# A change to a kernel

A Trainium2 kernel in raw Bass. Each change is traced through the code before it is run; then its result is given, and at the end why.

## The inputs

The reference program's inputs, by name, type and shape:

~~~text
x: float32 [8, 112, 256]
ctx_768: float32 [8, 375, 192]
g_xattn: float32 [1]
g_ffn: float32 [1]
L0_xattn_Wq: float32 [256, 256]
L0_xattn_bq: float32 [256]
L0_xattn_Wk: float32 [192, 256]
L0_xattn_bk: float32 [256]
L0_xattn_Wv: float32 [192, 256]
L0_xattn_bv: float32 [256]
L0_xattn_Wo: float32 [256, 256]
L0_xattn_bo: float32 [256]
L0_ffn_wg: float32 [256, 8]
L0_ffn_W: float32 [8, 256, 256]
L0_ffn_b: float32 [8, 256]
~~~

## The kernel

This version passes the check below. Parts that the changes do not touch are left out, as marked.

~~~python
from contextlib import ExitStack
import concourse.bass as bass
from concourse import mybir
F32 = mybir.dt.float32
BF16 = mybir.dt.bfloat16
I32 = mybir.dt.int32
ALU = mybir.AluOpType
ACT = mybir.ActivationFunctionType
AX = mybir.AxisListType
B, NQ, D = 8, 112, 256
NK, DC = 375, 192
H, HD = 16, 16
E, CAP = 8, 112
SLOTS = E * CAP
EPS = 1e-5
SCALE = HD ** -0.5
KC = DC // 2
CHUNKS = [(0, 128), (128, 128), (256, NK - 256)]
NCH = len(CHUNKS)
G = H // 4
UNITS = G * NCH
QC = NK
KQ = NK + NQ
K_PART = (0, 0, 0, 1, 1, 2)
Q_PART = (0, 1, 2, 0, 1, 0)
PROD = HD * len(K_PART)
FAR = 4096
RING = 3
AT_K1, AT_Q1, AT_REST1 = 1, 2, 3
FIRST_HEADS = 1
AT_V2, AT_V2E = (7, 8), 9
AT_MAXT = 10
AT_ROUTE = 3
EARLY = 3
LAST = B - 1
ROW = 2 * D + 2
X1, GATE, TOKEN = D, 2 * D, 2 * D + 1
def heads_of(unit):
    at = 2 * (unit - FIRST_HEADS)
    return range(max(at, 0), min(at + 2, H))
def build(nc, x, ctxT, gx, gf, wq, bq, wk, wv, wo, bo, wg, wT, be, out):
    slots = nc.dram_tensor("slots", (SLOTS, ROW), F32).ap()
    out_rows = out.rearrange("b n d -> (b n) d")
    with ExitStack() as stack:
        def sb(name, shape, dt=F32):
            return stack.enter_context(nc.sbuf_tensor(name, shape, dt))
        def sem(name):
            return stack.enter_context(nc.semaphore(name))
        wq_sb = sb("wq_sb", [128, 2, D])
        bq_sb = sb("bq_sb", [1, D])
        wk_sb = sb("wk_sb", [128, 2, D])
        wv_sb = sb("wv_sb", [128, 2, D])
# ... lines 53 to 61 left out
        ones_row = sb("ones_row", [1, NQ])
        k_pad = sb("k_pad", [128, NK], BF16)
        half = sb("half", [NQ, B])
        before = sb("before", [NQ, NQ], BF16)
# ... lines 66 to 69 left out
        ctx_sb = sb("ctx_sb", [128, RING, 2, NK])
        st1 = sb("st1", [NQ, B, 6])
        mv1 = sb("mv1", [NQ, B, 2])
        ve1 = sb("ve1", [NQ, B])
        rs1 = sb("rs1", [NQ, B])
        xn = sb("xn", [NQ, B, D])
        xnT = sb("xnT", [128, B, 2, NQ])
        parts = sb("parts", [128, RING, 3, 2, KQ], BF16)
        rest = sb("rest", [128, 2, KQ])
        k6 = sb("k6", [128, RING, H, NK], BF16)
        q6 = sb("q6", [128, RING, H, NQ], BF16)
        v_sb = sb("v_sb", [128, RING, NCH, H, 32])
# ... lines 82 to 110 left out
        sc = [stack.enter_context(nc.psum_tensor(f"sc{i}", [128, 512], F32)) for i in range(2)]
        stp = [stack.enter_context(nc.psum_tensor(f"stp{i}", [128, 512], F32)) for i in range(2)]
        pj = [stack.enter_context(nc.psum_tensor(f"pj{i}", [128, 512], F32)) for i in range(2)]
        pv = stack.enter_context(nc.psum_tensor("pv", [128, 512], F32))
        misc = stack.enter_context(nc.psum_tensor("misc", [128, 512], F32))
        s_x = sem("first_x_loaded")
        s_xrest = sem("x_rest_loaded")
        s_gate = sem("gates_loaded")
        s_tanh = sem("tanh_ready")
        s_wk = sem("wk_loaded")
        s_wqv = sem("wq_wv_loaded")
        s_wo = sem("wo_loaded")
        s_bo = sem("bo_loaded")
        s_tbo = sem("bo_times_tanh_ready")
        s_xbo = sem("bo_added_to_x")
        s_ident = sem("identity_ready")
        s_kpad = sem("k_pad_ready")
# ... lines 128 to 134 left out
        s_xnT = sem("xnT_in_psum")
        s_xnTe = sem("xnT_ready")
        s_kq = sem("kq_in_psum")
        s_hi = sem("kq_hi_ready")
        s_rest = sem("kq_rest_ready")
        s_mid = sem("kq_mid_ready")
        s_parts = sem("kq_parts_ready")
        s_lo = sem("rest_used")
        s_first = sem("first_kq_read")
        s_k6 = sem("kq_rows_laid")
        s_v = sem("v_in_psum")
        s_ve = sem("v_ready")
        s_sc = sem("scores_in_psum")
        s_max = sem("max_taken")
        s_mT = sem("maxT_in_psum")
        s_mh = sem("max_hi_ready")
        s_mp = sem("max_parts_ready")
# ... lines 152 to 186 left out
            def __init__(self):
                self.n = {}
            def __call__(self, s, more=1):
                had = self.n.get(s.name, (s, 0))[1]
                self.n[s.name] = (s, had + more)
                return had + more
        def settle(eng, seen):
            eng.drain()
            for s, n in seen.n.values():
                eng.sem_inc(s, -n)
            seen.n = {}
        def turns(eng, seen, step):
            for t in range(2):
                step(t, t)
            settle(eng, seen)
            with eng.Fori(0, (B - 2) // RING) as i:
                for k in range(RING):
                    step(2 + k, 2 + k + RING * i)
                settle(eng, seen)
            for t in range(B, B + 2):
                step(t, t)
        def front(t):
            return t < B
        def maxima(t):
            return 1 <= t <= B
        def attention(t):
            return t >= 2
        block = stack.enter_context(nc.Block())
        @block.sync
        def _(sp):
            seen = Seen()
            ctx_b = ctxT.rearrange("c p b n -> p b c n")
            sp.dma_start(wk_sb[:, :, :], wk.rearrange("c p n -> p c n")).then_inc(s_wk, 16)
            sp.dma_start(ctx_sb[0:KC, 0, :, :], ctx_b[:, 0, :, :]).then_inc(s_ctx, 16)
            sp.dma_start(wq_sb[:, :, :], wq.rearrange("c p n -> p c n")).then_inc(s_wqv, 16)
            sp.dma_start(bq_sb[:, :], bq).then_inc(s_wqv, 16)
            sp.dma_start(x_sb[:, 1:B, :], x.rearrange("b p d -> p b d")[:, 1:B, :])\
              .then_inc(s_xrest, 16)
            sp.dma_start(wv_sb[:, :, :], wv.rearrange("c p n -> p c n")).then_inc(s_wqv, 16)
            sp.dma_start(ctx_sb[0:KC, 1, :, :], ctx_b[:, 1, :, :]).then_inc(s_ctx1, 16)
            def step(t, tb):
                if front(t):
                    if t > 1:
                        sp.dma_start(ctx_sb[0:KC, t % RING, :, :],
                                     ctx_b[:, bass.ds(tb, 1), :, :]).then_inc(s_ctx, 16)
                    for part in range(3):
                        sp.wait_ge(s_parts, seen(s_parts))
                        for j in range(len(K_PART)):
                            at = slice(HD * j, HD * (j + 1))
                            if K_PART[j] == part:
                                sp.dma_start(k6[at, t % RING, :, :],
                                             parts[:, t % RING, part, :, 0:NK]).then_inc(s_k6, 16)
                            if Q_PART[j] == part:
                                sp.dma_start(q6[at, t % RING, :, :],
                                             parts[:, t % RING, part, :, QC:KQ]).then_inc(s_k6, 16)
                if t == B:
                    sp.wait_ge(s_empty, seen(s_empty))
                    sp.dma_start(slots.rearrange("(e c) d -> c e d", e=E), xin[:, :, :])\
                      .then_inc(s_cleared, 16)
            turns(sp, seen, step)
            out_v = out.rearrange("b n d -> n b d")
            for lo, hi in ((0, LAST), (LAST, B)):
                sp.wait_ge(s_x1, seen(s_x1))
                sp.dma_start(out_v[:, lo:hi, :], rows[:, lo:hi, X1:X1 + D]).then_inc(s_outx, 16)
            sp.wait_ge(s_scat, seen(s_scat, 16 * B))
            for e in range(E):
                sp.dma_start(xin[:, e, :], slots[e * CAP:(e + 1) * CAP, :]).then_inc(s_xin[e], 16)
        @block.tensor
        def _(pe):
            seen = Seen()
            pe.wait_ge(s_ident, seen(s_ident, 3))
            def turn_xn(lo, hi, bank):
                for b in range(lo, hi):
                    pe.wait_ge(s_xn, seen(s_xn))
                    for c in range(2):
                        at = (2 * (b - lo) + c) * NQ
                        mm = pe.transpose(bank[:, at:at + NQ], xn[:, b, c * 128:(c + 1) * 128],
                                          ident[0:NQ, 0:NQ])
                mm.then_inc(s_xnT, 1)
            def project_k(t, m):
                if m == 0:
                    ctx = s_ctx1 if t == 1 else s_ctx
                    pe.wait_ge(ctx, seen(ctx, 16))
                    if t > 0:
                        pe.wait_ge(s_ve, seen(s_ve, 2))
                    if t == 1:
                        pe.wait_ge(s_first, seen(s_first))
                for c in range(2):
                    pe.matmul(pj[m][:, 0:NK], wk_sb[:, c, m * 128:(m + 1) * 128],
                              ctx_sb[:, t % RING, c, :], start=(c == 0), stop=(c == 1))
            def project_q(t, tb, m):
                cols = slice(m * 128, (m + 1) * 128)
                if t == 0 and m == 0:
                    turn_xn(0, 1, misc)
                    pe.wait_ge(s_wqv, seen(s_wqv, 48))
                    pe.wait_ge(s_xnTe, seen(s_xnTe))
                for c in range(2):
                    pe.matmul(pj[m][:, QC:KQ], wq_sb[:, c, cols], xnT[:, bass.ds(tb, 1), c, :],
                              start=(c == 0), stop=False)
                pe.matmul(pj[m][:, QC:KQ], bq_sb[:, cols], ones_row[:, :],
                          start=False, stop=True).then_inc(s_kq, 1)
            def project_v(t, n, c):
                bank = (stp if t == 0 else pj)[n // 2]
                k0, kn = CHUNKS[n]
                at = (n % 2) * D
                mm = pe.matmul(bank[0:kn, at:at + D], ctx_sb[:, t % RING, c, k0:k0 + kn],
                               wv_sb[:, c, :], start=(c == 0), stop=(c == 1))
                if n > 0 and c == 1:
                    mm.then_inc(s_v, 1)
            def scores(b3, h):
                pe.wait_ge(s_max, seen(s_max))
                pe.matmul(sc[h % 2][0:NQ, 0:NK], q6[0:PROD, b3, h, :], k6[0:PROD, b3, h, :],
                          start=True, stop=True).then_inc(s_sc, 1)
            def scores_T(b3, n):
                g, c = divmod(n, NCH)
                k0, kn = CHUNKS[c]
                for j in range(4):
                    h = 4 * g + j
                    mm = pe.matmul(stp[n % 2][0:kn, j * NQ:(j + 1) * NQ],
                                   k6[:, b3, h, k0:k0 + kn], q6[:, b3, h, :], start=True, stop=True)
                mm.then_inc(s_st, 1)
            def probs_v(b3, n):
                g, c = divmod(n, NCH)
                kn = CHUNKS[c][1]
                pe.wait_ge(s_p, seen(s_p))
                for j in range(4):
                    mm = pe.matmul(pv[32 * j:32 * j + 32, g * NQ:(g + 1) * NQ],
                                   v_sb[0:kn, b3, c, 4 * g + j, :],
                                   prob[0:kn, n % 2, j * NQ:(j + 1) * NQ],
                                   start=(c == 0), stop=(c == NCH - 1), tile_position=(0, 32 * j))
                if n == UNITS - 1:
                    mm.then_inc(s_pv, 1)
            def turn_xn2(b):
                pe.wait_ge(s_xn2, seen(s_xn2))
                for c in range(2):
                    mm = pe.transpose(sc[b % 2][:, c * NQ:(c + 1) * NQ],
                                      rows[:, b, c * 128:(c + 1) * 128], ident[0:NQ, 0:NQ])
                mm.then_inc(s_x2T, 1)
            def logits(b):
                pe.wait_ge(s_x2Te, seen(s_x2Te))
                for c in range(2):
                    mm = pe.matmul(pj[0][0:NQ, b * E:(b + 1) * E], x2T[:, b, c, :], wg_sb[:, c, :],
                                   start=(c == 0), stop=(c == 1))
                if b >= LAST - 1:
                    mm.then_inc(s_lg, 1)
            def places(lo, hi):
                pe.wait_ge(s_mask, seen(s_mask))
                for b in range(hi - 1):
                    at = max(lo, b + 1)
                    pe.matmul(pj[1][0:NQ, (at - lo) * E:(hi - lo) * E], every[:, :],
                              maskb[:, b:b + 1, :].to_broadcast([NQ, hi - at, E]),
                              start=(b == 0), stop=False, skip_group_check=True)
                pe.matmul(pj[1][0:NQ, 0:(hi - lo) * E], before[:, :], maskb[:, lo:hi, :],
                          start=False, stop=True, skip_group_check=True).then_inc(s_place, 1)
            def step(t, tb):
                if t == B:
                    pe.wait_ge(s_ve, seen(s_ve, 2))
                if t == B + 1:
                    pe.wait_ge(s_wg, seen(s_wg, 16))
                    pe.wait_ge(s_tri, seen(s_tri, 2))
                for n in range(UNITS):
                    if front(t) and n == 0:
                        project_k(t, 0)
                        project_q(t, tb, 0)
                    if attention(t):
                        if n == 0:
                            pe.wait_ge(s_mrow, seen(s_mrow, 48))
                        scores_T((t - 2) % RING, n)
                    if maxima(t):
                        if n == FIRST_HEADS:
                            pe.wait_ge(s_k6, seen(s_k6, 16 * 2 * len(K_PART)))
                        for h in heads_of(n):
                            scores((t - 1) % RING, h)
                    if front(t) and n == AT_K1:
                        project_k(t, 1)
                    if front(t) and n == AT_Q1:
                        project_q(t, tb, 1)
                    if 0 < t < B and n in AT_V2:
                        project_v(t, 2, AT_V2.index(n))
                    if maxima(t) and n == AT_MAXT:
                        pe.wait_ge(s_max, seen(s_max, 0) + 2)
                        pe.transpose(misc[0:H, 0:NQ], nmax[:, :], ident[0:NQ, 0:NQ])\
                          .then_inc(s_mT, 1)
                    if attention(t) and n > 0:
                        probs_v((t - 2) % RING, n - 1)
                    if t == B + 1 and AT_ROUTE <= n < AT_ROUTE + LAST:
                        turn_xn2(n - AT_ROUTE)
                    if t == B + 1 and AT_ROUTE < n <= AT_ROUTE + LAST:
                        logits(n - AT_ROUTE - 1)
                if attention(t):
                    probs_v((t - 2) % RING, UNITS - 1)
                if front(t):
                    for n in ((2, 0, 1) if t == 0 else (0, 1)):
                        for c in range(2):
                            project_v(t, n, c)
                if t == 0:
                    turn_xn(1, 3, sc[0])
                    turn_xn(3, 5, sc[1])
                    turn_xn(5, 7, misc)
                    pe.wait_ge(s_xnTe, seen(s_xnTe))
                    turn_xn(7, 8, sc[0])
                    pe.wait_ge(s_xnTe, seen(s_xnTe, 3))
                if t == 0:
                    pe.wait_ge(s_ident, seen(s_ident))
                if t == 1:
                    pe.wait_ge(s_wo, seen(s_wo, 16))
                    pe.wait_ge(s_pad, seen(s_pad, 17))
                    pe.wait_ge(s_vones, seen(s_vones))
                if t == B + 1:
                    places(0, LAST)
# ... lines 397 to 408 left out
            def product(e):
                pe.wait_ge(s_xinTe, seen(s_xinTe))
                if e >= len(banks):
                    pe.wait_ge(s_yb, e - len(banks) + 1)
                for c in range(2):
                    mm = pe.matmul(banks[e % len(banks)][0:CAP, 0:D], xinT[:, e, c, :],
                                   wT_sb[:, e, c, :], start=(c == 0), stop=(c == 1))
                mm.then_inc(s_y, 1)
# ... lines 417 to 427 left out
        def _(act):
            seen = Seen()
            act.dma_start(x_sb[:, 0, :], x[0, :, :]).then_inc(s_x, 16)
            for n, g in enumerate((gx, gf)):
                act.dma_start(gate_sb[:, n:n + 1], g.partition_broadcast(NQ)).then_inc(s_gate, 16)
            act.dma_start(bo_sb[:, :], bo.partition_broadcast(NQ)).then_inc(s_bo, 16)
            act.dma_start(wo_sb[:, :, :], wo).then_inc(s_wo, 16)
            act.wait_ge(s_kpad, seen(s_kpad))
            act.dma_start(k6[PROD:128, :, :, :].rearrange("p r h n -> p (r h) n"),
                          k_pad[PROD:128, :].unsqueeze(1).to_broadcast([128 - PROD, RING * H, NK]))\
               .then_inc(s_pad, 16)
            act.wait_ge(s_gate, seen(s_gate, 32))
            nc.scalar.activation(tanh_sb[:, :], gate_sb[:, :], ACT.Tanh).then_inc(s_tanh, 1)
            def leave(dst, src, signal):
                nc.scalar.activation(dst, src, ACT.Copy).then_inc(signal, 1)
            def leave_hi(t, m):
                act.wait_ge(s_kq, seen(s_kq))
                leave(parts[:, t % RING, 0, m, :], pj[m][:, 0:KQ], s_hi)
            def copy_mid(t, m):
                act.wait_ge(s_rest, seen(s_rest))
                if m == 1:
                    act.sem_inc(s_parts, 1)
                leave(parts[:, t % RING, 1, m, :], rest[:, m, :], s_mid)
            def leave_v2(t):
                act.wait_ge(s_v, seen(s_v))
                kn = CHUNKS[2][1]
                leave(v_sb[0:kn, t % RING, 2, :, 0:HD],
                      (stp if t == 0 else pj)[1][0:kn, 0:D].rearrange("p (h d) -> p h d", h=H), s_ve)
            def step(t, tb):
                for n in range(UNITS):
                    if t == 0 and n == 0:
                        act.wait_ge(s_xnT, seen(s_xnT))
                        leave(xnT[:, 0, :, :].rearrange("p c n -> p (c n)"), misc[:, 0:2 * NQ], s_xnTe)
                    if front(t) and n == 0:
                        leave_hi(t, 0)
                    if attention(t):
                        act.wait_ge(s_st, seen(s_st))
                        kn = CHUNKS[n % NCH][1]
                        nc.scalar.activation(prob[0:kn, n % 2, :], stp[n % 2][0:kn, 0:4 * NQ],
                                             ACT.Exp, scale=SCALE).then_inc(s_p, 1)
                    if front(t) and n == 0:
                        copy_mid(t, 0)
                    if front(t) and n == AT_Q1:
                        leave_hi(t, 1)
                    if front(t) and n == AT_REST1:
                        copy_mid(t, 1)
                    if 0 < t < B and n == AT_V2E:
                        leave_v2(t)
                    if maxima(t) and n == AT_MAXT:
                        act.wait_ge(s_mT, seen(s_mT))
                        leave(mparts[:, 0, :], misc[0:H, 0:NQ], s_mh)
                    if t == B + 1 and AT_ROUTE <= n < AT_ROUTE + LAST:
                        b = n - AT_ROUTE
                        act.wait_ge(s_x2T, seen(s_x2T))
                        leave(x2T[:, b, :, :].rearrange("p c n -> p (c n)"), sc[b % 2][:, 0:2 * NQ],
                              s_x2Te)
                if maxima(t):
                    act.wait_ge(s_mp, seen(s_mp))
                    for j in range(3):
                        act.dma_start(q6[PROD + j:PROD + j + 1, (t - 1) % RING, :, :],
                                      mparts[:, j, :]).then_inc(s_mrow, 16)
                if front(t):
                    if t == 0:
                        leave_v2(t)
                    act.wait_ge(s_v, seen(s_v))
                    leave(v_sb[:, t % RING, 0:2, :, 0:HD],
                          (stp if t == 0 else pj)[0][:, :].rearrange("p (c h d) -> p c h d", c=2, h=H),
                          s_ve)
                if t == 0:
                    for lo, hi, bank in ((1, 3, sc[0]), (3, 5, sc[1]), (5, 7, misc), (7, 8, sc[0])):
                        act.wait_ge(s_xnT, seen(s_xnT))
                        leave(xnT[:, lo:hi, :, :].rearrange("p b c n -> p (b c n)"),
                              bank[:, 0:2 * (hi - lo) * NQ], s_xnTe)
                if t == B:
                    act.dma_start(wg_sb[:, :, :], wg.rearrange("c p e -> p c e")).then_inc(s_wg, 16)
                    act.dma_start(wT_sb[:, :, :, :], wT.rearrange("e c p f -> p e c f"))\
                       .then_inc(s_wT, 16)
                    act.dma_start(be_sb[:, :, :], be.partition_broadcast(NQ)).then_inc(s_be, 16)
            def router_exp(lo, hi):
                act.wait_ge(s_shift, seen(s_shift))
                nc.scalar.activation(expd[:, lo:hi, :], shifted[:, lo:hi, :], ACT.Exp)\
                    .then_inc(s_exp, 1)
            turns(act, seen, step)
            router_exp(0, LAST)
            act.wait_ge(s_x2T, seen(s_x2T))
            leave(x2T[:, LAST, :, :].rearrange("p c n -> p (c n)"), sc[LAST % 2][:, 0:2 * NQ], s_x2Te)
            router_exp(LAST, B)
            for e in range(E):
                act.wait_ge(s_xinT, seen(s_xinT))
                leave(xinT[:, e, :, :].rearrange("p c n -> p (c n)"), sc[e % 2][:, 0:2 * CAP], s_xinTe)
        @block.vector
        def _(dve):
            seen = Seen()
            def link(ins):
                ins.then_inc(s_chain, 1)
                dve.wait_ge(s_chain, seen(s_chain))
            def statistics(lo, hi):
                for b in range(lo, hi):
                    link(nc.vector.bn_stats(st1[:, b, :], x_sb[:, b, :]))
                for b in range(lo, hi):
                    ins = nc.vector.bn_aggr(mv1[:, b, :], st1[:, b, :])
                ins.then_inc(s_stat, 1)
            def normalise(lo, hi):
                dve.wait_ge(s_rstd, seen(s_rstd))
                for b in range(lo, hi):
                    nc.vector.tensor_scalar(xn[:, b, :], x_sb[:, b, :], mv1[:, b, 0:1], rs1[:, b:b + 1],
                                            ALU.subtract, ALU.mult).then_inc(s_xn, 1)
            def route(lo, hi):
                lg = pj[0][0:NQ, lo * E:hi * E].rearrange("p (b e) -> p b e", e=E)
                each = [NQ, hi - lo, E]
                dve.wait_ge(s_lg, seen(s_lg))
                link(nc.vector.tensor_reduce(lmax[:, lo:hi], lg, axis=AX.X, op=ALU.max))
                top = lmax[:, lo:hi].unsqueeze(2).to_broadcast(each)
# ... lines 541 to 549 left out
            def assign(lo, hi):
                dve.wait_ge(s_place, seen(s_place))
                before_me = pj[1][0:NQ, 0:(hi - lo) * E].rearrange("p (b e) -> p b e", e=E)
                link(nc.vector.tensor_tensor(own[:, lo:hi, :], before_me, maskb[:, lo:hi, :], ALU.mult))
# ... lines 554 to 558 left out
                link(nc.vector.scalar_tensor_tensor(slot2[:, lo:hi], kept[:, lo:hi], -float(FAR),
                                                    slotf[:, lo:hi], ALU.mult, ALU.add))
                dve.wait_ge(s_exp, seen(s_exp))
                link(nc.vector.tensor_reduce(esum[:, lo:hi], expd[:, lo:hi, :], axis=AX.X, op=ALU.add))
                link(nc.vector.reciprocal(esum[:, lo:hi], esum[:, lo:hi]))
# ... lines 564 to 567 left out
            def statistics_2(lo, hi):
                for b in range(lo, hi):
                    ins = nc.vector.bn_aggr(mv2[:, b, :], st2[:, b, :])
                ins.then_inc(s_stat, 1)
            def normalise_2(lo, hi):
                dve.wait_ge(s_rstd, seen(s_rstd))
                for b in range(lo, hi):
                    nc.vector.tensor_scalar(rows[:, b, 0:D], rows[:, b, X1:X1 + D], mv2[:, b, 0:1],
                                            rs2[:, b:b + 1], ALU.subtract, ALU.mult).then_inc(s_xn2, 1)
            nc.vector.memset(ctx_sb[KC:128, 0, :, :], 1.0).then_inc(s_ident, 1)
            nc.vector.memset(ones_row[:, :], 1.0).then_inc(s_ident, 1)
            dve.sem_inc(s_max, 2)
            dve.wait_ge(s_x, seen(s_x, 16))
            statistics(0, 1)
            normalise(0, 1)
            def step(t, tb):
                if t == B + 1:
                    dve.drain().then_inc(s_x1, 1)
                    statistics_2(0, LAST)
                    normalise_2(0, LAST)
                for n in range(UNITS):
                    if maxima(t):
                        for h in heads_of(n):
                            dve.wait_ge(s_sc, seen(s_sc))
                            nc.vector.tensor_reduce(nmax[:, h:h + 1], sc[h % 2][0:NQ, 0:NK], axis=AX.X,
                                                    op=ALU.max, negate=True).then_inc(s_max, 1)
                    if t == 0 and n == 0:
                        dve.wait_ge(s_xrest, seen(s_xrest, 16))
                        statistics(1, B)
                    for m in range(2):
                        if front(t) and n == (0, AT_Q1)[m]:
                            dve.wait_ge(s_hi, seen(s_hi))
                            if t > 0 and m == 0:
                                dve.wait_ge(s_lo, seen(s_lo))
                            nc.vector.tensor_tensor(rest[:, m, :], pj[m][:, 0:KQ],
                                                    parts[:, t % RING, 0, m, :], ALU.subtract)\
                                .then_inc(s_rest, 1)
                    if t == 0 and n == 0:
                        normalise(1, B)
                    if maxima(t) and n == AT_MAXT:
                        dve.wait_ge(s_mh, seen(s_mh))
                        link(nc.vector.tensor_tensor(mrest[:, :], misc[0:H, 0:NQ], mparts[:, 0, :],
                                                     ALU.subtract))
                        link(nc.vector.tensor_copy(mparts[:, 1, :], mrest[:, :]))
                        nc.vector.tensor_tensor(mparts[:, 2, :], mrest[:, :], mparts[:, 1, :],
                                                ALU.subtract).then_inc(s_mp, 1)
                if t == 0:
                    dve.drain().then_inc(s_first, 1)
                    dve.wait_ge(s_tanh, seen(s_tanh))
                    dve.wait_ge(s_bo, seen(s_bo, 16))
                    nc.vector.tensor_scalar(tbo[:, :], bo_sb[:, :], tanh_sb[:, 0:1], None, ALU.mult)\
                        .then_inc(s_tbo, 1)
                if t == 1:
                    dve.wait_ge(s_xbo, seen(s_xbo))
                    dve.wait_ge(s_eno, seen(s_eno))
                if t == B + 1:
                    route(0, LAST)
                if attention(t):
                    dve.wait_ge(s_pv, seen(s_pv))
                    blocks = NQ * G // 32
                    turned = pvT[:, :].rearrange("p (k i) -> p k i", i=32)
# ... lines 629 to 639 left out
                if attention(t):
                    dve.wait_ge(s_op, seen(s_op))
                    tok = bass.ds(tb - 2, 1)
                    link(nc.vector.scalar_tensor_tensor(rows[:, tok, X1:X1 + D], misc[0:NQ, 0:D],
# ... lines 644 to 647 left out
            statistics_2(LAST, B)
            dve.drain().then_inc(s_x1, 1)
            normalise_2(LAST, B)
            route(LAST, B)
            assign(LAST, B)
            dve.wait_ge(s_be, seen(s_be, 16))
            banks = (pj[0], pj[1], stp[0], stp[1])
            for e in range(E):
                dve.wait_ge(s_y, seen(s_y))
                nc.vector.tensor_tensor(yb[:, e, :], banks[e % 4][0:CAP, 0:D], be_sb[:, e, :], ALU.add)\
                    .then_inc(s_yb, 1)
# ... lines 659 to 663 left out
        def _(pool):
            seen = Seen()
            def link(ins):
                ins.then_inc(s_pchain, 1)
                pool.wait_ge(s_pchain, seen(s_pchain))
            def rstd(ve, mv, rs, lo, hi):
                pool.wait_ge(s_stat, seen(s_stat))
                link(nc.gpsimd.tensor_scalar(ve[:, lo:hi], mv[:, lo:hi, 1], EPS, None, ALU.add))
                nc.gpsimd.tensor_tensor(rs[:, lo:hi], ve[:, lo:hi], half[:, lo:hi], ALU.pow)\
                    .then_inc(s_rstd, 1)
            def scatter(lo, hi):
                for b in range(lo, hi):
                    nc.gpsimd.indirect_dma_start(
                        slots, bass.IndirectOffsetOnAxis(ap=slot[:, b:b + 1], axis=0), rows[:, b, :],
                        None, bounds_check=SLOTS - 1, oob_is_err=False).then_inc(s_scat, 16)
            link(nc.gpsimd.memset(ident[:, :], 0.0))
            nc.gpsimd.affine_select(out=ident[:, :], in_=ident[:, :], compare_op=ALU.not_equal,
                                    fill=1.0, base=0, pattern=[[-1, 128]],
                                    channel_multiplier=1).then_inc(s_ident, 1)
            link(nc.gpsimd.memset(half[:, :], -0.5))
            link(nc.gpsimd.memset(k_pad[PROD:128, :], 0.0))
# ... lines 685 to 687 left out
            pool.drain()
            nc.gpsimd.memset(ctx_sb[KC:128, 1:RING, :, :], 1.0).then_inc(s_ident, 1)
            nc.gpsimd.memset(q6[PROD:128, :, :, :].bitcast(F32), 0.0).then_inc(s_pad, 1)
            pool.drain()
            def constants():
                nc.gpsimd.memset(v_sb[:, :, :, :, HD:32], 1.0).then_inc(s_vones, 1)
                link(nc.gpsimd.memset(xin[:, :, :], 0.0))
                nc.gpsimd.iota(xin[:, :, TOKEN].bitcast(I32), pattern=[[0, E]], base=FAR,
# ... lines 696 to 701 left out
                                        fill=0.0, base=0, pattern=[[1, NQ]],
                                        channel_multiplier=-1).then_inc(s_tri, 1)
                nc.gpsimd.iota(expert_no[:, :, :], pattern=[[0, B], [1, E]], base=0,
                               channel_multiplier=0, allow_small_or_imprecise_dtypes=True)\
                    .then_inc(s_eno, 1)
            def step(t, tb):
                if t == 0:
                    rstd(ve1, mv1, rs1, 1, B)
                if front(t):
                    for m in range(2):
                        pool.wait_ge(s_mid, seen(s_mid))
                        if m == 1:
                            pool.sem_inc(s_parts, 1)
                        ins = nc.gpsimd.tensor_tensor(parts[:, t % RING, 2, m, :], rest[:, m, :],
                                                      parts[:, t % RING, 1, m, :], ALU.subtract)
                        if m == 0:
                            link(ins)
                            pool.sem_inc(s_lo, 1)
                    ins.then_inc(s_parts, 1)
                if t == 0:
                    pool.wait_ge(s_tbo, seen(s_tbo))
                    nc.gpsimd.tensor_tensor(x_sb[:, :, :], x_sb[:, :, :],
                                            tbo[:, :].unsqueeze(1).to_broadcast([NQ, B, D]),
                                            ALU.add).then_inc(s_xbo, 1)
                    constants()
                if t == B + 1:
                    rstd(ve2, mv2, rs2, 0, LAST)
# ... lines 729 to 737 left out
            for e in range(E):
                pool.wait_ge(s_res, seen(s_res))
                nc.gpsimd.indirect_dma_start(
                    out_rows, bass.IndirectOffsetOnAxis(
                        ap=xin[:, e, TOKEN:TOKEN + 1].bitcast(I32), axis=0), res[:, e, :],
                    None, bounds_check=B * NQ - 1, oob_is_err=False).then_inc(s_out, 16)
            pool.wait_ge(s_out, seen(s_out, 16 * E))
def kernel(x, ctx_768, g_xattn, g_ffn, L0_xattn_Wq, L0_xattn_bq, L0_xattn_Wk, L0_xattn_bk,
# ... lines 746 to 749 left out
    def by_dim(w):
        w = np.asarray(w)
        lead = w.shape[:-1]
        return w.reshape(*lead, H // 2, 2, HD).transpose(*range(len(lead)), -2, -1, -3).reshape(*lead, D)
    def with_bias(w, b):
        laid = np.zeros((2, 128, D), w.dtype)
        laid[:, 0:KC, :] = w.reshape(2, KC, D)
        laid[1, KC, :] = b
        return laid
# ... lines 759 to 774 left out
    args = [nc.dram_tensor(n, a.shape, mybir.dt.from_np(a.dtype), kind="ExternalInput").ap()
            for n, a in arrays.items()]
    args.append(nc.dram_tensor("out", (B, NQ, D), F32, kind="ExternalOutput").ap())
# ... lines 778 to 780 left out
~~~

## The check

Each version is built for the chip and then run in the instruction-level simulator with its race detector on. The run must end, and the outputs must be finite and agree with the reference within bounds. A version can fail by a data race, a semaphore race, a deadlock, NaN or inf, wrong values, a read of memory that it has not written, or a refusal by the build. The simulator fills memory that was never written with NaN and refuses most reads of bytes that still belong to an earlier tile. The race detector takes semaphore waits and drains, with what follows from them, as order. Queue order serves between TensorE's matmuls and transposes, except in the row-tile case below; on another engine it does not order a compute instruction's write after an earlier compute instruction's read, whatever the distance. It also counts as data races, when nothing orders them, two engines on one PSUM bank and 32-partition quadrant, reads included; two matmuls from different row tiles of one tiling mode into one bank and quadrant; and two Pool instructions in which different Q7 cores both read or both write the same 16 partitions, the cores being counted from each operand's start partition. A wait on an engine's compute instruction covers its earlier compute instructions. Most reads of SBUF or PSUM bytes last written under another tensor's name are refused, padding included.

## Change 1, to the kernel above

~~~diff
--- before.py
+++ after.py
@@ -26,9 +26,9 @@
 PROD = HD * len(K_PART)
 FAR = 4096
 RING = 3
-AT_K1, AT_Q1, AT_REST1 = 1, 2, 3
+AT_K1, AT_Q1, AT_SPLIT1 = (1, 2), (3, 4), 5
 FIRST_HEADS = 1
-AT_V2, AT_V2E = (7, 8), 9
+AT_V2, AT_V2E = (6, 7), 9
 AT_MAXT = 10
 AT_ROUTE = 3
 EARLY = 3
@@ -118,7 +118,8 @@
         s_gate = sem("gates_loaded")
         s_tanh = sem("tanh_ready")
         s_wk = sem("wk_loaded")
-        s_wqv = sem("wq_wv_loaded")
+        s_wq = sem("wq_loaded")
+        s_wv = sem("wv_loaded")
         s_wo = sem("wo_loaded")
         s_bo = sem("bo_loaded")
         s_tbo = sem("bo_times_tanh_ready")
@@ -218,11 +219,11 @@
             ctx_b = ctxT.rearrange("c p b n -> p b c n")
             sp.dma_start(wk_sb[:, :, :], wk.rearrange("c p n -> p c n")).then_inc(s_wk, 16)
             sp.dma_start(ctx_sb[0:KC, 0, :, :], ctx_b[:, 0, :, :]).then_inc(s_ctx, 16)
-            sp.dma_start(wq_sb[:, :, :], wq.rearrange("c p n -> p c n")).then_inc(s_wqv, 16)
-            sp.dma_start(bq_sb[:, :], bq).then_inc(s_wqv, 16)
+            sp.dma_start(wq_sb[:, :, :], wq.rearrange("c p n -> p c n")).then_inc(s_wq, 16)
+            sp.dma_start(bq_sb[:, :], bq).then_inc(s_wq, 16)
             sp.dma_start(x_sb[:, 1:B, :], x.rearrange("b p d -> p b d")[:, 1:B, :])\
               .then_inc(s_xrest, 16)
-            sp.dma_start(wv_sb[:, :, :], wv.rearrange("c p n -> p c n")).then_inc(s_wqv, 16)
+            sp.dma_start(wv_sb[:, :, :], wv.rearrange("c p n -> p c n")).then_inc(s_wv, 16)
             sp.dma_start(ctx_sb[0:KC, 1, :, :], ctx_b[:, 1, :, :]).then_inc(s_ctx1, 16)
             def step(t, tb):
                 if front(t):
@@ -263,30 +264,35 @@
                         mm = pe.transpose(bank[:, at:at + NQ], xn[:, b, c * 128:(c + 1) * 128],
                                           ident[0:NQ, 0:NQ])
                 mm.then_inc(s_xnT, 1)
-            def project_k(t, m):
-                if m == 0:
+            def project_k(t, m, c):
+                if m == 0 and c == 0:
                     ctx = s_ctx1 if t == 1 else s_ctx
                     pe.wait_ge(ctx, seen(ctx, 16))
                     if t > 0:
                         pe.wait_ge(s_ve, seen(s_ve, 2))
                     if t == 1:
                         pe.wait_ge(s_first, seen(s_first))
+                pe.matmul(pj[m][:, 0:NK], wk_sb[:, c, m * 128:(m + 1) * 128],
+                          ctx_sb[:, t % RING, c, :], start=(c == 0), stop=(c == 1))
+            def project_q(t, tb, m, c):
+                cols = slice(m * 128, (m + 1) * 128)
+                if t == 0 and m == 0 and c == 0:
+                    turn_xn(0, 1, misc)
+                    pe.wait_ge(s_wq, seen(s_wq, 32))
+                if t < 2 and m == 0 and c == 0:
+                    pe.wait_ge(s_xnTe, seen(s_xnTe))
+                pe.matmul(pj[m][:, QC:KQ], wq_sb[:, c, cols], xnT[:, bass.ds(tb, 1), c, :],
+                          start=(c == 0), stop=False)
+                if c == 1:
+                    pe.matmul(pj[m][:, QC:KQ], bq_sb[:, cols], ones_row[:, :],
+                              start=False, stop=True).then_inc(s_kq, 1)
+            def project_kq(t, tb, m):
                 for c in range(2):
-                    pe.matmul(pj[m][:, 0:NK], wk_sb[:, c, m * 128:(m + 1) * 128],
-                              ctx_sb[:, t % RING, c, :], start=(c == 0), stop=(c == 1))
-            def project_q(t, tb, m):
-                cols = slice(m * 128, (m + 1) * 128)
-                if t == 0 and m == 0:
-                    turn_xn(0, 1, misc)
-                    pe.wait_ge(s_wqv, seen(s_wqv, 48))
-                    pe.wait_ge(s_xnTe, seen(s_xnTe))
+                    project_k(t, m, c)
                 for c in range(2):
-                    pe.matmul(pj[m][:, QC:KQ], wq_sb[:, c, cols], xnT[:, bass.ds(tb, 1), c, :],
-                              start=(c == 0), stop=False)
-                pe.matmul(pj[m][:, QC:KQ], bq_sb[:, cols], ones_row[:, :],
-                          start=False, stop=True).then_inc(s_kq, 1)
+                    project_q(t, tb, m, c)
             def project_v(t, n, c):
-                bank = (stp if t == 0 else pj)[n // 2]
+                bank = (stp if t < 2 else pj)[n // 2]
                 k0, kn = CHUNKS[n]
                 at = (n % 2) * D
                 mm = pe.matmul(bank[0:kn, at:at + D], ctx_sb[:, t % RING, c, k0:k0 + kn],
@@ -338,6 +344,21 @@
                               start=(b == 0), stop=False, skip_group_check=True)
                 pe.matmul(pj[1][0:NQ, 0:(hi - lo) * E], before[:, :], maskb[:, lo:hi, :],
                           start=False, stop=True, skip_group_check=True).then_inc(s_place, 1)
+            def lead_in(t, tb):
+                project_kq(t, tb, 1)
+                if t == 0:
+                    pe.wait_ge(s_wv, seen(s_wv, 16))
+                for n in (2, 0, 1):
+                    for c in range(2):
+                        project_v(t, n, c)
+                if t == 0:
+                    turn_xn(1, 3, sc[0])
+                    pe.wait_ge(s_ident, seen(s_ident))
+                else:
+                    turn_xn(3, 5, sc[1])
+                    turn_xn(5, 7, misc)
+                    turn_xn(7, 8, sc[0])
+                    pe.wait_ge(s_xnTe, seen(s_xnTe, 3))
             def step(t, tb):
                 if t == B:
                     pe.wait_ge(s_ve, seen(s_ve, 2))
@@ -346,8 +367,9 @@
                     pe.wait_ge(s_tri, seen(s_tri, 2))
                 for n in range(UNITS):
                     if front(t) and n == 0:
-                        project_k(t, 0)
-                        project_q(t, tb, 0)
+                        project_kq(t, tb, 0)
+                    if t < 2 and n == 0:
+                        lead_in(t, tb)
                     if attention(t):
                         if n == 0:
                             pe.wait_ge(s_mrow, seen(s_mrow, 48))
@@ -355,14 +377,18 @@
                     if maxima(t):
                         if n == FIRST_HEADS:
                             pe.wait_ge(s_k6, seen(s_k6, 16 * 2 * len(K_PART)))
-                        for h in heads_of(n):
+                        for h in heads_of(n)[0:1]:
                             scores((t - 1) % RING, h)
-                    if front(t) and n == AT_K1:
-                        project_k(t, 1)
-                    if front(t) and n == AT_Q1:
-                        project_q(t, tb, 1)
-                    if 0 < t < B and n in AT_V2:
-                        project_v(t, 2, AT_V2.index(n))
+                    if 2 <= t < B:
+                        if n in AT_K1:
+                            project_k(t, 1, AT_K1.index(n))
+                        if n in AT_Q1:
+                            project_q(t, tb, 1, AT_Q1.index(n))
+                        if n in AT_V2:
+                            project_v(t, 2, AT_V2.index(n))
+                    if maxima(t):
+                        for h in heads_of(n)[1:2]:
+                            scores((t - 1) % RING, h)
                     if maxima(t) and n == AT_MAXT:
                         pe.wait_ge(s_max, seen(s_max, 0) + 2)
                         pe.transpose(misc[0:H, 0:NQ], nmax[:, :], ident[0:NQ, 0:NQ])\
@@ -375,19 +401,10 @@
                         logits(n - AT_ROUTE - 1)
                 if attention(t):
                     probs_v((t - 2) % RING, UNITS - 1)
-                if front(t):
-                    for n in ((2, 0, 1) if t == 0 else (0, 1)):
+                if 2 <= t < B:
+                    for n in range(2):
                         for c in range(2):
                             project_v(t, n, c)
-                if t == 0:
-                    turn_xn(1, 3, sc[0])
-                    turn_xn(3, 5, sc[1])
-                    turn_xn(5, 7, misc)
-                    pe.wait_ge(s_xnTe, seen(s_xnTe))
-                    turn_xn(7, 8, sc[0])
-                    pe.wait_ge(s_xnTe, seen(s_xnTe, 3))
-                if t == 0:
-                    pe.wait_ge(s_ident, seen(s_ident))
                 if t == 1:
                     pe.wait_ge(s_wo, seen(s_wo, 16))
                     pe.wait_ge(s_pad, seen(s_pad, 17))
@@ -452,7 +469,12 @@
                 act.wait_ge(s_v, seen(s_v))
                 kn = CHUNKS[2][1]
                 leave(v_sb[0:kn, t % RING, 2, :, 0:HD],
-                      (stp if t == 0 else pj)[1][0:kn, 0:D].rearrange("p (h d) -> p h d", h=H), s_ve)
+                      (stp if t < 2 else pj)[1][0:kn, 0:D].rearrange("p (h d) -> p h d", h=H), s_ve)
+            def leave_v01(t):
+                act.wait_ge(s_v, seen(s_v))
+                leave(v_sb[:, t % RING, 0:2, :, 0:HD],
+                      (stp if t < 2 else pj)[0][:, :].rearrange("p (c h d) -> p c h d", c=2, h=H), s_ve)
+            XN_TURNS = (((1, 3, sc[0]),), ((3, 5, sc[1]), (5, 7, misc), (7, 8, sc[0])))
             def step(t, tb):
                 for n in range(UNITS):
                     if t == 0 and n == 0:
@@ -467,12 +489,22 @@
                                              ACT.Exp, scale=SCALE).then_inc(s_p, 1)
                     if front(t) and n == 0:
                         copy_mid(t, 0)
-                    if front(t) and n == AT_Q1:
+                    if 2 <= t < B:
+                        if n == AT_Q1[1]:
+                            leave_hi(t, 1)
+                        if n == AT_SPLIT1:
+                            copy_mid(t, 1)
+                        if n == AT_V2E:
+                            leave_v2(t)
+                    if t < 2 and n == 0:
                         leave_hi(t, 1)
-                    if front(t) and n == AT_REST1:
                         copy_mid(t, 1)
-                    if 0 < t < B and n == AT_V2E:
                         leave_v2(t)
+                        leave_v01(t)
+                        for lo, hi, bank in XN_TURNS[t]:
+                            act.wait_ge(s_xnT, seen(s_xnT))
+                            leave(xnT[:, lo:hi, :, :].rearrange("p b c n -> p (b c n)"),
+                                  bank[:, 0:2 * (hi - lo) * NQ], s_xnTe)
                     if maxima(t) and n == AT_MAXT:
                         act.wait_ge(s_mT, seen(s_mT))
                         leave(mparts[:, 0, :], misc[0:H, 0:NQ], s_mh)
@@ -486,18 +518,8 @@
                     for j in range(3):
                         act.dma_start(q6[PROD + j:PROD + j + 1, (t - 1) % RING, :, :],
                                       mparts[:, j, :]).then_inc(s_mrow, 16)
-                if front(t):
-                    if t == 0:
-                        leave_v2(t)
-                    act.wait_ge(s_v, seen(s_v))
-                    leave(v_sb[:, t % RING, 0:2, :, 0:HD],
-                          (stp if t == 0 else pj)[0][:, :].rearrange("p (c h d) -> p c h d", c=2, h=H),
-                          s_ve)
-                if t == 0:
-                    for lo, hi, bank in ((1, 3, sc[0]), (3, 5, sc[1]), (5, 7, misc), (7, 8, sc[0])):
-                        act.wait_ge(s_xnT, seen(s_xnT))
-                        leave(xnT[:, lo:hi, :, :].rearrange("p b c n -> p (b c n)"),
-                              bank[:, 0:2 * (hi - lo) * NQ], s_xnTe)
+                if 2 <= t < B:
+                    leave_v01(t)
                 if t == B:
                     act.dma_start(wg_sb[:, :, :], wg.rearrange("c p e -> p c e")).then_inc(s_wg, 16)
                     act.dma_start(wT_sb[:, :, :, :], wT.rearrange("e c p f -> p e c f"))\
@@ -580,6 +602,13 @@
             dve.wait_ge(s_x, seen(s_x, 16))
             statistics(0, 1)
             normalise(0, 1)
+            def split(t, m):
+                dve.wait_ge(s_hi, seen(s_hi))
+                if t > 0 and m == 0:
+                    dve.wait_ge(s_lo, seen(s_lo))
+                nc.vector.tensor_tensor(rest[:, m, :], pj[m][:, 0:KQ],
+                                        parts[:, t % RING, 0, m, :], ALU.subtract)\
+                    .then_inc(s_rest, 1)
             def step(t, tb):
                 if t == B + 1:
                     dve.drain().then_inc(s_x1, 1)
@@ -591,19 +620,18 @@
                             dve.wait_ge(s_sc, seen(s_sc))
                             nc.vector.tensor_reduce(nmax[:, h:h + 1], sc[h % 2][0:NQ, 0:NK], axis=AX.X,
                                                     op=ALU.max, negate=True).then_inc(s_max, 1)
+                    if front(t) and n == 0:
+                        split(t, 0)
                     if t == 0 and n == 0:
                         dve.wait_ge(s_xrest, seen(s_xrest, 16))
-                        statistics(1, B)
-                    for m in range(2):
-                        if front(t) and n == (0, AT_Q1)[m]:
-                            dve.wait_ge(s_hi, seen(s_hi))
-                            if t > 0 and m == 0:
-                                dve.wait_ge(s_lo, seen(s_lo))
-                            nc.vector.tensor_tensor(rest[:, m, :], pj[m][:, 0:KQ],
-                                                    parts[:, t % RING, 0, m, :], ALU.subtract)\
-                                .then_inc(s_rest, 1)
+                        statistics(1, 3)
+                    if front(t) and n == (0 if t < 2 else AT_Q1[1]):
+                        split(t, 1)
                     if t == 0 and n == 0:
-                        normalise(1, B)
+                        dve.drain().then_inc(s_first, 1)
+                        normalise(1, 3)
+                        statistics(3, B)
+                        normalise(3, B)
                     if maxima(t) and n == AT_MAXT:
                         dve.wait_ge(s_mh, seen(s_mh))
                         link(nc.vector.tensor_tensor(mrest[:, :], misc[0:H, 0:NQ], mparts[:, 0, :],
@@ -612,7 +640,6 @@
                         nc.vector.tensor_tensor(mparts[:, 2, :], mrest[:, :], mparts[:, 1, :],
                                                 ALU.subtract).then_inc(s_mp, 1)
                 if t == 0:
-                    dve.drain().then_inc(s_first, 1)
                     dve.wait_ge(s_tanh, seen(s_tanh))
                     dve.wait_ge(s_bo, seen(s_bo, 16))
                     nc.vector.tensor_scalar(tbo[:, :], bo_sb[:, :], tanh_sb[:, 0:1], None, ALU.mult)\
@@ -705,8 +732,6 @@
                                channel_multiplier=0, allow_small_or_imprecise_dtypes=True)\
                     .then_inc(s_eno, 1)
             def step(t, tb):
-                if t == 0:
-                    rstd(ve1, mv1, rs1, 1, B)
                 if front(t):
                     for m in range(2):
                         pool.wait_ge(s_mid, seen(s_mid))
@@ -717,8 +742,11 @@
                         if m == 0:
                             link(ins)
                             pool.sem_inc(s_lo, 1)
+                        if t == 0 and m == 0:
+                            rstd(ve1, mv1, rs1, 1, 3)
                     ins.then_inc(s_parts, 1)
                 if t == 0:
+                    rstd(ve1, mv1, rs1, 3, B)
                     pool.wait_ge(s_tbo, seen(s_tbo))
                     nc.gpsimd.tensor_tensor(x_sb[:, :, :], x_sb[:, :, :],
                                             tbo[:, :].unsqueeze(1).to_broadcast([NQ, B, D]),
~~~

### Trace

1. The diff, in order.
- Constants: `AT_K1`/`AT_Q1` become pairs, `AT_SPLIT1 = 5`, `AT_V2 = (6, 7)`.
- `s_wqv` becomes `s_wq` (32) and `s_wv` (16), both raised by SP.
- `project_k`/`project_q` take `c`; `project_kq` does a whole `m`; `s_xnTe` is also waited at t=1; V uses `stp` for t<2.
- New `lead_in`: m=1 K/Q, all of V and the x transposes, at n=0 of t=0 and t=1.
- PE `step`: scores split around the projections, old tail blocks removed.
- ACT: `leave_v01`, `XN_TURNS`, m=1 and V copies at n=0 for t<2.
- DVE: `split`, statistics in batches 1..2 and 3..7, `s_first` moved earlier.
- Pool: `rstd` in two parts, the first between m=0 and m=1.

2. Weights. PE waits `s_wq` 32 before its first Q matmul and `s_wv` 16 before its first V matmul. The DMAs raise exactly 32 and 16, so each wait needs all of its DMAs. The wait on `s_wk` is not in a printed line and is not touched by the diff.

3. Transposes. `s_xnT` rises once per `turn_xn`: 1, 2 at t=0; 3, 4, 5 at t=1. ACT waits 1, 2 and then 3, 4, 5. PE waits `s_xnTe` 1, then 2 at t=1, then 5. `sc[0]` is filled by (1,3) and refilled by (7,8). ACT's read of the first is behind `s_xnTe` 2, waited before `lead_in(1)`. `misc` is behind value 1. `xnT[:, 1:3]` is ready at value 2, and 3..7 at value 5, before t=2.

4. Does the start-up block? DVE at t=0: split 0, statistics(1,3), split 1, drain, normalise(1,3), statistics(3,B), normalise(3,B). Pool: m=0, rstd(1,3), m=1, rstd(3,B). `s_stat` 2 precedes split 1. Pool's first rstd needs only that and `s_mid` 1. ACT reaches `copy_mid(0,1)` after split 1. PE's `turn_xn(1,3)` needs normalise(1,3). No cycle appears. The first rstd lies in lines left out.

5. Are `pj` and `stp` free at t=1? PE waits `s_ve` 2 (ACT has read both `stp` banks) and `s_first`, which a drain after split(0,1) raises. DVE's splits follow ACT's reads through `s_hi`. Both pairs of banks are free.

6. Is `rest[:, 1, :]` overwritten at t=1 while Pool still reads it? `split` waits `s_lo` only for m=0. However, DVE passed normalise(3,B), which waits `s_rstd` 3, raised by a Pool instruction behind the t=0 m=1 subtraction. A wait covers the earlier ones, so this write is ordered. The same edge orders ACT's next `sem_inc(s_parts, 1)` after Pool's third one of t=0.

7. Steady turns, t=2. m=1 goes to `pj[1]` at n=1,2,3,4; V2 goes into the same bank at n=6. Has DVE read `pj[1]` by then? DVE at n=4 reduces heads 6, 7, then splits; n=5 reduces 8, 9. PE at n=6 issues `scores(10)` first, whose `s_max` value 11 with the preload of 2 means head 8 is reduced. That covers split 1, and V2 follows it. ACT's `leave_hi` at n=4 precedes the split. Reuse of `pj` from t=1 is covered by the `s_max` waits of t=1, since both splits precede head 0. ACT's `copy_mid` at n=5 waits on a split that needs only `s_hi` and reductions already fed, so nothing blocks.

8. What did the old position of m=1 order? Old PE at t=1: n=1 `pe.wait_ge(s_k6, seen(s_k6, 16 * 2 * len(K_PART)))`, value 192; then `project_k(t, 1)`; then at n=2 `project_q(t, tb, 1)`. So the m=1 product of turn 1, ACT's `sem_inc(s_parts, 1)` and SP's DMAs of turn 1 all came after the wait on turn 0's twelve DMAs.
Now `lead_in(1, 1)` runs at n=0 and the wait still stands at n=1.

9. Follow SP. At t=0 it waits `s_parts` 1, 2, 3 and issues 3+2, 2+2, 1+2 = 12 DMAs, each adding 16 to `s_k6`: 192. At t=1 it waits `s_parts` 4 and issues five more DMAs with `.then_inc(s_k6, 16)`. SP never waits on `s_k6`.
What raises `s_parts` to 4? ACT in `copy_mid(1, 1)`, after `s_rest`, after split(1,1), after `s_hi`, after `s_kq` 4 from PE's `project_kq(1, tb, 1)`. Behind that stand `s_ctx1`, `s_ve`, `s_first`, `s_xnTe` 2, and on DVE `s_lo` and `s_rstd`. The `s_rstd` edge of step 6 proves that Pool has computed the parts of t=0, not that SP's DMAs have landed.

10. Can another wait close it? `s_wo`, `s_pad` and `s_vones` on PE come at the end of t=1. `s_xrest` and `s_wv` concern other, earlier transfers; completion order on a DMA queue gives nothing for later ones. The Trainium skill, in DMA: Bandwidth & Descriptors, says completion is not FIFO per issuing engine, and that with in-flight DMAs sharing a semaphore, a later one's engine completions can fill an earlier one's count.
So PE's wait for 192 can be met by, say, eleven DMAs of t=0 plus 16 from t=1. The increments of turn 1 are not ordered after that wait. `scores(0, 0)` could then read `q6`/`k6` slot 0 before the last rows have landed, which is the data consequence of the same fault.

11. Later trips: at t=2 the wait for 384 stands at n=1 before `project_k(2, 1, 0)`, and it covers t=1's DMAs before t=2's can be issued. After the settle the same holds for each trip. The fault is confined to turns 0 and 1.

12. Does `s_ctx` suffer likewise? SP issues the t=2 load after `s_parts` 6, and PE's wait for 16 was passed at t=0, with `s_ctx1` separate for t=1. It is ordered. `s_v` and `s_ve` each have one raising engine, in order.

13. Weighing. Banks, `rest`, `xnT` and the start-up order hold. The `s_k6` wait of t=1 has lost the order that kept the next turn's increments behind it, and this is missing on every schedule, though slow DMAs would be needed for wrong data. The forecast is a semaphore race on `s_k6`; an unordered read of `k6`/`q6` is the second possible label.

Verdict before the run: it fails with a semaphore race (chance of passing: 6 in 100).

### Result

The version failed with a semaphore race.

~~~text
SemaphoreRace: PE (I-254) waits for semaphore $129 kq_rows_laid >= 192, which can be met by SP (I-60) (incremented it to 16), SP (I-61) (incremented it to 32), SP (I-62) (incremented it to 48), SP (I-63) (incremented it to 64), SP (I-64) (incremented it to 80), SP (I-65) (incremented it to 96), SP (I-67) (incremented it to 112), SP (I-68) (incremented it to 128), SP (I-69) (incremented it to 144), SP (I-70) (incremented it to 160), SP (I-72) (incremented it to 176), SP (I-73) (incremented it to 192) and also by SP (I-65) (incremented it to 96), SP (I-67) (incremented it to 112), SP (I-68) (incremented it to 128), SP (I-69) (incremented it to 144), SP (I-70) (incremented it to 160), SP (I-72) (incremented it to 176), SP (I-73) (incremented it to 192), SP (I-75) (incremented it to 208), SP (I-76) (incremented it to 224), SP (I-77) (incremented it to 240), SP (I-78) (incremented it to 256),
~~~

## Trying a fix

Steps 8 to 10 found this fault: I-254 is the wait for 192 on kq_rows_laid, I-60 to I-73 are turn 0's twelve DMAs, I-75 to I-78 belong to turn 1. The wait must precede lead_in's m=1 products, which let s_parts reach 4.

~~~diff
--- before.py
+++ after.py
@@ -346,4 +346,6 @@
                           start=False, stop=True, skip_group_check=True).then_inc(s_place, 1)
             def lead_in(t, tb):
+                if t == 1:
+                    pe.wait_ge(s_k6, seen(s_k6, 16 * 2 * len(K_PART)))
                 project_kq(t, tb, 1)
                 if t == 0:
@@ -376,5 +378,5 @@
                         scores_T((t - 2) % RING, n)
                     if maxima(t):
-                        if n == FIRST_HEADS:
+                        if n == FIRST_HEADS and t > 1:
                             pe.wait_ge(s_k6, seen(s_k6, 16 * 2 * len(K_PART)))
                         for h in heads_of(n)[0:1]:
~~~

Turn 1's s_parts, and so its DMAs, now follow PE's wait for 192 through s_kq, s_hi and s_rest. The count stays one 192 per turn, since the wait at n=1 is kept only for t > 1. Turn 0's DMAs need nothing from PE's turn 1, so no deadlock should arise. The scores of turn 0 still follow the wait. A second hidden race in the start-up is the main remaining risk. Chance of passing: 89 in 100.

The patched version passed the check.

The pass confirms that turn 1's `lead_in` now issues its m=1 product only after turn 0's twelve DMAs have landed; it was not run on a chip. The patch cures the fault. It gives up one overlap: m=1, V and the transposes of turn 1 can no longer run while those DMAs are in flight. The rest of the change stands. Later turns kept their wait ahead of m=1 and needed no mending.

## Why change 1 failed

The deciding rule is that, for a wait that counts DMA increments, an increment which the wait does not count must be ordered after that wait, or after the increments it counts. DMAs give no such order among themselves: the Trainium skill, in DMA: Bandwidth & Descriptors, says that completion is not FIFO. In the first kernel the `s_k6` wait preceded `project_k(t, 1)`. In change 1 `lead_in` issues the m=1 product of turn 1 ahead of that wait, so turn 1's DMAs can add to the count of 192. A chip could then read rows of `k6` or `q6` that have not landed.

The trace in hindsight. The forecast was right, and by the real cause. Steps 8 to 10 decided it.

Step 9 is false in "3+2, 2+2, 1+2 = 12": `K_PART` gives 3, 2, 1 and `Q_PART` gives 3, 2, 1, so the parts carry 6, 4 and 2 DMAs, as the ids show. "Five more DMAs" is false too: turn 1's first part has six.

Step 11 is false in "at t=2 the wait for 384": `settle` runs after t=1 and takes off 192, so that wait is for 192.

Steps 2, 4 and 6 lean on left-out lines for the `s_wk` wait and the first `rstd`. The result confirms the doubt over `s_k6`. The message does not report the early read in step 10. The patched version excludes that as well, since only turn 0's DMAs can have raised `s_k6` when PE passes its wait.

To carry over. When work of the next turn is moved ahead of a wait on a DMA semaphore, follow it through the other engines to the next DMAs on that semaphore. If they can be issued before the wait is passed, and nothing else orders them after the completion of the transfers that it counts, the count can be met without all of those transfers.
